# A change to a kernel

A Trainium2 kernel in raw Bass. Each change is traced through the code before it is run; then its result is given, and at the end why.

## The inputs

From the reference program:

~~~python
kernel_name = 'mk_metaformer_d1_conv_nchw768_r4_93a065'
~~~

The reference program's inputs, by name, type and shape:

~~~text
x: float32 [8, 192, 16, 16]
L0_conv_Wq: float32 [192, 192]
L0_conv_Wk: float32 [192, 192]
L0_conv_Wv: float32 [192, 192]
L0_conv_Wb: float32 [192, 12]
L0_conv_Wo: float32 [192, 192]
L0_ffn_gate_w: float32 [8, 192]
L0_ffn_gate_b: float32 [8]
L0_ffn_w_fc: float32 [8, 768, 192]
L0_ffn_b_fc: float32 [8, 768]
L0_ffn_w_proj: float32 [8, 192, 768]
L0_ffn_b_proj: float32 [8, 192]
~~~

## The kernel

This version passes the check below. Parts that the changes do not touch are left out, as marked.

~~~python
from contextlib import ExitStack
import concourse.bass as bass
from concourse import mybir
B, C, L = 8, 192, 256
TP = 128
NT = B * L // TP
H, D, CH = 12, 16, 16
NC = L // CH
HC = C // 2
KVW = 2 * H * D
QBW = H * D + H
E, HID = 8, 768
HB = HID // 128
ID0, MS0, MU0, MP0, BM0, TB0 = 0, 128, 160, 192, 194, 290
WIDE = 2 * TP
# ... lines 16 to 18 left out
NX = B * L // TP
# ... lines 20 to 29 left out
QT, HS = 2, 2
# ... lines 31 to 33 left out
ONE = 1
# ... lines 35 to 37 left out
def program(nc, x, consts, wqkvb, wo, gate, wfc, bias, wproj, out):
    f32, f16 = mybir.dt.float32, mybir.dt.float16
    ALU, ACT, AX = mybir.AluOpType, mybir.ActivationFunctionType, mybir.AxisListType
    ds = bass.ds
    ctx = ExitStack()
    with ctx:
# ... lines 44 to 48 left out
        def sem(name):
            semaphores.append(held_by[0].enter_context(nc.semaphore(name)))
            return semaphores[-1]
        s_cst = sem("s_cst")
        def sem2(name):
            return [sem(f"{name}{u}") for u in range(2)]
# ... lines 55 to 60 left out
        d_x = dram("d_x", (TP, NT, 2 * C), f16)
        d_b = dram("d_b", (2, E * (HID + C)), f16)
        cst = sb("cst", [128, CW])
        ident = cst[:, ID0:ID0 + 128]
        x_sb = sb("x_sb", [128, NT, C])
        r_sb = sb("r_sb", [128, NT, C])
        st_sb = sb("st_sb", [128, NT, 6])
        mean = sb("mean", [128, NT])
        rstd = sb("rstd", [128, NT])
# ... lines 70 to 76 left out
        ps = ctx.enter_context(nc.psum_tensor("ps", [128, 8, 512], f32))
# ... lines 78 to 92 left out
        gth = sb("gth", [HC + 1, 2, E], f16)
        gtl = sb("gtl", [HC + 1, 2, E], f16)
# ... lines 95 to 137 left out
        def load_inverse(eng, c):
            at = c % (NT // QT) * B
            for g in range(HS):
                eng.dma_start(mtc[c % DEEP][:, g * LH:(g + 1) * LH, :].rearrange("p h j -> p (h j)"),
                              inverses[c // (NT // QT)][LP * g + at:LP * g + at + B, :, :, :]
# ... lines 143 to 149 left out
        def eliminate(eng, math, lane_n, lane_m, m, done, first):
            rows, w = CH - 1 - m, m + 1
            pr = prod[:, 0:rows * LH * w].rearrange("p (i h j) -> p i h j", i=rows, h=LH)
# ... lines 153 to 155 left out
            math.tensor_tensor(
                pr, lane_n[:, m + 1:CH, :, m].unsqueeze(3).broadcast_to([128, rows, LH, w]),
                lane_m[:, 0:w, :, m].rearrange("p j h -> p h j").unsqueeze(1).broadcast_to([128, rows, LH, w]),
                ALU.mult).then_inc(done, 1)
            eng.wait_ge(done, first + 2 * m + 1)
            math.tensor_tensor(below, below, pr, ALU.subtract).then_inc(done, 1)
        held_by[0] = early
        PARTS = ((0, 4), (4, NT))
        s_x, s_w, s_wo = sem2("s_x"), sem("s_w"), sem("s_wo")
        s_bn, s_mv, s_sq, s_rs = sem("s_bn"), sem("s_mv"), sem("s_sq"), sem("s_rs")
        s_dv = sem("s_dv")
        s_eps = sem("s_eps")
# ... lines 168 to 173 left out
        def by_constant(eng, *values):
            for value in values:
                if not isinstance(value, int):
                    eng.compute_val(ONE + value)
            eng.wait_ge(s_cst, ONE + 16)
        def norm_statistics(chain, eps_done, lo, hi):
            me, mo = st_sb[:, lo:hi, 1], st_sb[:, lo:hi, 4]
            mn, ta, tb = mean[:, lo:hi], tmpa[:, lo:hi], tmpb[:, lo:hi]
            chain(nc.vector.tensor_tensor(mn, me, mo, ALU.add))
            chain(nc.vector.tensor_scalar(mn, mn, 0.5, None, ALU.mult))
            chain(nc.vector.tensor_tensor(ta, me, mn, ALU.subtract))
# ... lines 185 to 187 left out
        with ExitStack() as mix:
# ... lines 189 to 206 left out
            t_ready, t_added, tT_filled, tT_out = sem("t_ready"), sem("t_added"), sem("tT_filled"), sem("tT_out")
            tT_high, wq_high, wq_low = sem("tT_high"), sem("wq_high"), sem("wq_low")
            kv_done, qb_done, kv_out, qb_out = sem("kv_done"), sem("qb_done"), sem("kv_out"), sem("qb_out")
            sn_done = sem("sn_done")
            sq_done, ss_done, bt_done, rn_done, qn_in = (sem("sq_done"), sem("ss_done"), sem("bt_done"),
                                                         sem("rn_done"), sem("qn_in"))
            kn_done = sem("kn_done")
            kT_filled, qT_filled, kT_out, qT_out = (sem("kT_filled"), sem("qT_filled"), sem("kT_out"),
                                                    sem("qT_out"))
            g_done, g_out, nb_in, n_ready = sem2("g_done"), sem("g_out"), sem("nb_in"), sem2("n_ready")
            st_kv, st_n, st_pt, st_q = sem2("st_kv"), sem2("st_n"), sem2("st_pt"), sem2("st_q")
            pads = sem("pads")
# ... lines 219 to 222 left out
            def batch_steps(eng, step, before_last_two=None):
                with eng.Fori(0, B // 2 - 1) as r:
# ... lines 225 to 228 left out
                step(B - 2, 0, B // 2 - 1, 1)
                step(B - 1, 1, B // 2 - 1, 0)
            s_inv = sem("s_inv")
            ln_ld = sem("ln_ld")
            with nc.Block() as block:
                @block.sync
                def _(sp):
# ... lines 236 to 246 left out
                    def store_kvq(b, u, n):
                        by_constant(sp, b + 1, n + 1)
                        sp.wait_ge(kn_done, ONE + b + 1)
                        sp.dma_start(d_kv[ds(2 * b, 2), :, :].rearrange("t p c -> p t c"),
                                     kvw[u][:, :, :, :].rearrange("p t h d -> p t (h d)")).then_inc(st_kv[u], 16)
                        sp.dma_start(d_q[ds(2 * b, 2), :, :].rearrange("t p c -> p t c"),
                                     qw[u][:, :, :, :].rearrange("p t h d -> p t (h d)")).then_inc(st_q[u], 16)
                    def step(b, u, n, ahead):
                        for j in range(2):
                            if j and ahead:
                                store_kvq(b + 1, 1 - u, n + u)
                            by_constant(sp, b + 1)
                            sp.wait_ge(n_ready[j], ONE + b + 1)
                            sp.dma_start(d_n[ds(2 * b + j, 1), :, :].rearrange("t p c -> (t p) c"),
                                         nw[j][:, :, :, :].rearrange("p a r i -> p (a r i)")).then_inc(st_n[j] if b + 1 < B else end_n, 16)
                            sp.dma_start(d_pt[ds(2 * b + j, 1), :, :].rearrange("t p c -> (t p) c"),
                                         ptw[j][:, :, :, :].rearrange("p a r i -> p (a r i)")).then_inc(st_pt[j] if b + 1 < B else end_p, 16)
                    store_kvq(0, 0, 0)
                    for b in range(B):
                        if b + 1 == B:
# ... lines 267 to 269 left out
                        step(b, b % 2, b // 2, 2 if b + 2 < B else 1 if b + 1 < B else 0)
# ... lines 271 to 280 left out
                    for u in range(2):
                        sp.wait_ge(st_kv[u], ONE + 16 * (B // 2))
                        sp.wait_ge(st_pt[u], ONE + 16 * (B - 1))
                        sp.wait_ge(st_n[u], ONE + 16 * (B - 1))
                        sp.wait_ge(st_q[u], ONE + 16 * (B // 2))
                @block.gpsimd
                def _(pool):
# ... lines 288 to 298 left out
                    def residual(b, u):
                        pool.wait_ge(t_ready, ONE + b + 1)
                        nc.gpsimd.tensor_tensor(r_sb[:, ds(2 * b, 2), :], x_sb[:, ds(2 * b, 2), :],
# ... lines 302 to 327 left out
                    with pool.Fori(0, B // 4) as r:
                        step(2 * r, 0, r, 2)
                        step(2 * r + 1, 1, r, 2)
                    for b in range(B // 2, B):
                        step(b, b % 2, b // 2, 2 if b + 2 < B else 1 if b + 1 < B else 0)
                        inverse(b)
                @block.scalar
                def _(act):
                    act.wait_ge(s_eps, ONE + 2)
                    def deviation(part):
                        lo, hi = PARTS[part]
                        act.wait_ge(s_mv, ONE + part + 1)
                        nc.scalar.activation(rstd[:, lo:hi], tmpa[:, lo:hi], ACT.Sqrt, bias=eps_c[:, 0:1])\
# ... lines 341 to 343 left out
                    nc.scalar.activation(wqh[:, :, :], wqkvb_sb[:, :, :], ACT.Copy, scale=WSCALE)
                    nc.scalar.activation(wqkvb_sb[:, :, :], wqkvb_sb[:, :, :], ACT.Copy, scale=WSCALE).then_inc(wq_high, 1)
                    deviation(0)
                    nc.scalar.activation(early_s[:, 1:2], eps_c[0:1, 0:1], ACT.Silu)
                    def out_tT(b, u):
# ... lines 349 to 351 left out
                        nc.scalar.activation(tTh[u][:, :, :, :].rearrange("p a b n -> p (a b n)"),
                                             ps[0:HC, tT_bank(b), :], ACT.Copy).then_inc(tT_high, 1)
                    def out_kvq(b, u, n, parts=(0, 1)):
                        for j in parts:
# ... lines 356 to 367 left out
                            nc.scalar.activation(beta[:, ds(2 * b + j, 1), :].rearrange("p t h -> p (t h)"),
# ... lines 369 to 375 left out
                    def step(b, u, n, ahead):
                        for j in range(2):
                            act.wait_ge(g_done[j], ONE + b)
                            for k, (filled, taken) in enumerate(((kT_filled, kT_out), (qT_filled, qT_out))):
                                act.wait_ge(filled, ONE + 2 * b + j + 1)
                                nc.scalar.activation(kqT[j][:, :, k, :],
                                                     ps[:, 1 - k, 0:3 * TP].rearrange("p (a n) -> p a n", a=3),
                                                     ACT.Copy).then_inc(taken, 1)
# ... lines 384 to 399 left out
                def _(dve):
# ... lines 401 to 413 left out
                    def inverse_deviation(part):
                        lo, hi = PARTS[part]
                        dve.wait_ge(s_sq, ONE + part + 1)
                        nc.vector.reciprocal(rstd[:, lo:hi], rstd[:, lo:hi]).then_inc(s_rs, 1)
# ... lines 418 to 420 left out
                    nc.vector.tensor_tensor(wql[:, :, :], wqkvb_sb[:, :, :], wqh[:, :, :], ALU.subtract).then_inc(wq_low, 1)
                    inverse_deviation(0)
                    dve.wait_ge(s_cst, ONE + 16)
                    def tokens(b, u):
# ... lines 425 to 427 left out
                        for j in range(2):
                            last = nc.vector.tensor_scalar(tw[u][:, j, :],
                                                           x_sb[:, ds(2 * b + j, 1), :].rearrange("p t c -> p (t c)"),
                                                           mean[:, ds(2 * b + j, 1)], rstd[:, ds(2 * b + j, 1)],
                                                           ALU.subtract, ALU.mult)
                        last.then_inc(t_ready, 1)
                    def low_t(b, u):
# ... lines 435 to 437 left out
                        nc.vector.tensor_tensor(tTl[u][:, :, :, :].rearrange("p a b n -> p (a b n)"),
                                                ps[0:HC, tT_bank(b), :],
                                                tTh[u][:, :, :, :].rearrange("p a b n -> p (a b n)"), ALU.subtract)\
                            .then_inc(tT_out, 1)
                    def sums(b, u):
                        dve.wait_ge(sq_done, ONE + 2 * b + 2)
                        nc.vector.tensor_reduce(ssw[u][:, :, :], sqw[u][:, :, :, :], AX.X, ALU.add).then_inc(ss_done, 1)
                        nc.vector.tensor_scalar(beta[:, ds(2 * b, 2), :], beta[:, ds(2 * b, 2), :], 0.5, 0.5,
# ... lines 446 to 459 left out
                    def scores_out(b, j):
                        scores = ps[:, 4:8, 0:3 * 64].rearrange("p r (a s i) -> p a r s i", a=3, s=2)
# ... lines 462 to 464 left out
                        nc.vector.tensor_tensor(
                            ptw[j][:, :, :, :], scores[:, :, :, 1, :],
                            cst[:, MU0:MU0 + 32].unsqueeze(1).unsqueeze(1).broadcast_to([128, 3, 4, 32]), ALU.mult)
                        nc.vector.tensor_tensor(
                            gm[:, :, :, :], scores[:, :, :, 0, :],
# ... lines 470 to 475 left out
                        nc.vector.tensor_tensor(
                            nw[j][:, :, :, :].rearrange("p a r i -> p (a r) i"),
                            nw[j][:, :, :, :].rearrange("p a r i -> p (a r) i"),
                            beta[:, ds(2 * b + j, 1), :].rearrange("p t h -> p (t h)").unsqueeze(2)
# ... lines 480 to 501 left out
                    for b in range(B):
                        step(b, b % 2, b // 2, 2 if b + 2 < B else 1 if b + 1 < B else 0)
                @block.tensor
                def _(pe):
# ... lines 506 to 511 left out
                    def token_transposes(b, u):
# ... lines 513 to 516 left out
                        for j in range(2):
                            for hf in range(2):
                                q = 2 * j + hf
                                last = nc.tensor.transpose(ps[0:HC, tT_bank(b), q * TP:(q + 1) * TP],
                                                           tw[u][:, j, hf * HC:(hf + 1) * HC], ident)
                        last.then_inc(tT_filled, 1)
                    def products(bank, j, u, first, width):
                        k = 0
                        for hf in range(2):
                            for ts, ws in ((tTh, wqh), (tTl, wqh), (tTh, wql)):
                                last = nc.tensor.matmul(ps[:, bank, 0:width], ts[u][:, j, hf, :],
                                                        ws[:, hf, first:first + width], start=(k == 0), stop=(k == 5))
# ... lines 529 to 537 left out
                    def step(b, u, n, ahead):
# ... lines 539 to 541 left out
                        for j in range(2):
                            for k, (src, filled, taken) in enumerate(((kvw[u], kT_filled, kT_out),
# ... lines 544 to 547 left out
                                for a in range(3):
                                    last = nc.tensor.transpose(
                                        ps[:, 1 - k, a * TP:(a + 1) * TP],
                                        src[:, j, 4 * a:4 * a + 4, :].rearrange("p h d -> p (h d)"), ident)
                                last.then_inc(filled, 1)
                        for j in range(2):
                            by_constant(pe, 2 * b + j + 1, 2 * b + j)
                            pe.wait_ge(kT_out, ONE + 2 * b + j + 1)
                            pe.wait_ge(qT_out, ONE + 2 * b + j + 1)
                            if j:
                                keep_busy(1, 3)
                                by_constant(pe, 2 * b + j)
                            pe.wait_ge(g_out, ONE + 2 * b + j)
                            for a in range(3):
                                for g in range(4):
                                    for q in range(4):
                                        rows, cols = slice(32 * q, 32 * q + D), slice(32 * g, 32 * g + 32)
                                        last = nc.tensor.matmul(ps[cols, 4 + q, 64 * a:64 * a + 64],
                                                                kqT[j][rows, a, 0, cols], kqT[j][rows, a, :, cols],
# ... lines 567 to 570 left out
                        if ahead == 2:
                            project(b + 2, u)
                    token_transposes(0, 0)
                    token_transposes(1, 1)
                    pe.wait_ge(wq_low, ONE + 1)
                    project(0, 0)
                    project(1, 1)
                    keep_busy(4, 8)
                    batch_steps(pe, step)
        with nc.Block() as block:
            @block.sync
            def _(sp):
                numbers = sorted(s.num for s in semaphores[1:])
                assert numbers == list(range(numbers[0], numbers[-1] + 1))
# ... lines 585 to 596 stand in the diff
        keys_in = sem("keys_in")
        s_out, one_rows, g_cols, g_met = sem("s_out"), sem("one_rows"), sem("g_cols"), sem("g_met")
        owner_in, take_in, give_in = sem("owner_in"), sem("take_in"), sem("give_in")
        HG, GW = 3, C // 3
        with ExitStack() as scan:
            def sbs(name, shape, dt=f32):
                return scan.enter_context(nc.sbuf_tensor(name, shape, dt))
            def of(name):
                return ctx.enter_context(nc.semaphore(name))
            mb = [sbs(f"mb{u}", [128, H, 2, CH]) for u in range(2)]
            wx = [sbs(f"wx{u}", [128, HG, 2, GW]) for u in range(2)]
            kx = [sbs(f"kx{u}", [128, HG, 2, GW]) for u in range(2)]
            qx = [sbs(f"qx{u}", [128, HG, 2, GW]) for u in range(2)]
            wT = [sbs(f"wT{u}", [128, HG, TP]) for u in range(2)]
# ... lines 611 to 640 left out
            with nc.Block() as block:
# ... lines 642 to 673 left out
                def _(pool):
# ... lines 675 to 681 left out
                    for c in range(NC):
# ... lines 683 to 689 left out
                        if c == 0:
                            pool.wait_ge(wo_h, 1)
                            nc.gpsimd.tensor_tensor(wol[:, :, :], wo_sb[:, :, :], woh[:, :, :], ALU.subtract)\
# ... lines 693 to 706 left out
                    chain(nc.gpsimd.tensor_copy(gth[:, :, :], gts[:, :, :]))
                    chain(nc.gpsimd.tensor_tensor(gtl[:, :, :], gts[:, :, :], gth[:, :, :], ALU.subtract))
# ... lines 709 to 714 left out
                    chain(nc.gpsimd.tensor_tensor(bql[:, :], bq[:, :], bqh[:, :], ALU.subtract))
                    chain(nc.gpsimd.tensor_copy(ident16[:, :], ident))
# ... lines 717 to 719 left out
                def _(dve):
# ... lines 721 to 733 left out
                    def expert_low(i):
# ... lines 735 to 739 left out
                        if i % 2 == 0:
                            dve.wait_ge(fs_hi, 4 * e + 2)
                            nc.vector.scalar_tensor_tensor(w_up[3][:, e, :], fc[:, 0:HID], WSCALE, w_up[0][:, e, :],
                                                           ALU.mult, ALU.subtract).then_inc(fs_lo, 1)
                        else:
                            dve.wait_ge(fs_hi, 4 * e + 4)
                            nc.vector.scalar_tensor_tensor(w_up[4][0:64, e, :], fc[0:64, HID:2 * HID], WSCALE,
                                                           w_up[1][0:64, e, :], ALU.mult, ALU.subtract).then_inc(fs_lo, 1)
                            nc.vector.scalar_tensor_tensor(pjl[:, e, :], pj, WSCALE, pjh[:, e, :],
                                                           ALU.mult, ALU.subtract).then_inc(fs_lo, 1)
                    def o_low(c):
# ... lines 751 to 753 left out
                        nc.vector.tensor_tensor(oTl[c % 2][:, :, :].rearrange("p a n -> p (a n)"), ps[0:HC, 7, 0:2 * TP],
                                                oTh[c % 2][:, :, :].rearrange("p a n -> p (a n)"), ALU.subtract)\
                            .then_inc(ol_done, 1)
                    def y_in(c):
                        dve.wait_ge(y_done, c + 1)
                        nc.vector.scalar_tensor_tensor(r_sb[:, c, :], ps[:, 7, 2 * TP:2 * TP + C], 1.0 / WSCALE, r_sb[:, c, :],
                                                       ALU.mult, ALU.add).then_inc(y_out, 1)
                        dve.wait_ge(y_out, c + 1)
                        nc.vector.bn_stats(st_sb[:, c, :], r_sb[:, c, :]).then_inc(bn_done, 1)
# ... lines 763 to 765 left out
                    for c in range(NC):
# ... lines 767 to 771 left out
                        nc.vector.tensor_tensor(uo[u][:, :], ub[u][:, :, :].rearrange("p h d -> p (h d)"), ps[:, 5, 0:C],
                                                ALU.subtract).then_inc(u_done, 1)
# ... lines 774 to 802 left out
                    nc.vector.reciprocal(rstd[:, :], rstd[:, :]).then_inc(sq2, 1)
                    dve.wait_ge(sq2, 2)
                @block.scalar
                def _(act):
                    def w_in(c):
# ... lines 808 to 812 left out
                        for a in range(2):
                            last = nc.scalar.activation(wx[u][:, :, a, :].rearrange("p g (h d) -> p g h d", d=D),
                                                        both[:, 0, :, :, :], ACT.Copy, scale=cst[:, MP0 + a:MP0 + a + 1])
# ... lines 816 to 818 left out
                        nc.scalar.activation(ub[u][:, :, :].rearrange("p (g h) d -> p g h d", g=HG), both[:, 1, :, :, :],
                                             ACT.Copy).then_inc(ub_done, 1)
                    def spread_q(c):
# ... lines 822 to 825 left out
                        for a in range(2):
                            last = nc.scalar.activation(qx[u][:, :, a, :].rearrange("p g (h d) -> p g h d", d=D),
                                                        qt[v][:, :, :].rearrange("p (g h) d -> p g h d", g=HG), ACT.Copy,
                                                        scale=cst[:, MP0 + a:MP0 + a + 1])
                        last.then_inc(qx_done, 1)
                    def spread_k(c):
# ... lines 832 to 835 left out
                        for a in range(2):
                            last = nc.scalar.activation(kx[u][:, :, a, :].rearrange("p g (h d) -> p g h d", d=D),
                                                        kvt[v][:, :, 0:D].rearrange("p (g h) d -> p g h d", g=HG), ACT.Copy,
                                                        scale=cst[:, MP0 + a:MP0 + a + 1])
                        last.then_inc(kx_done, 1)
                    def w_turned(c):
# ... lines 842 to 844 left out
                        nc.scalar.activation(wT[c % 2][:, :, :].rearrange("p g n -> p (g n)"), ps[:, 6, 0:HG * TP], ACT.Copy)\
                            .then_inc(w_out, 1)
                    def q_turned(c):
# ... lines 848 to 850 left out
                        nc.scalar.activation(qT[c % 2][:, :, :].rearrange("p g n -> p (g n)"), ps[:, 6, 0:HG * TP], ACT.Copy)\
                            .then_inc(q_out, 1)
                    def o_high(c):
# ... lines 854 to 856 left out
                        nc.scalar.activation(oTh[c % 2][:, :, :].rearrange("p a n -> p (a n)"), ps[0:HC, 7, 0:2 * TP],
                                             ACT.Copy).then_inc(oh_done, 1)
                    def o_in(c):
# ... lines 860 to 862 left out
                        nc.scalar.activation(ow[c % 2][:, :], ps[:, 5, C:2 * C], ACT.Copy).then_inc(ow_done, 1)
                    def expert_high(i):
                        e = i // 2
                        fc, pj = rows_of(e)
                        if i % 2 == 0:
# ... lines 868 to 871 left out
                            for k in range(2):
                                nc.scalar.activation(w_up[k][:, e, :], fc[:, k * HID:(k + 1) * HID], ACT.Copy,
                                                     scale=WSCALE).then_inc(fs_hi, 1)
                        else:
                            if e == STAGED:
                                act.wait_ge(fs_lo, 3 * STAGED)
                            nc.scalar.activation(w_up[2][:, e, :], fc[:, 2 * HID:3 * HID], ACT.Copy, scale=WSCALE)\
                                .then_inc(fs_hi, 1)
                            nc.scalar.activation(pjh[:, e, :], pj, ACT.Copy, scale=WSCALE).then_inc(fs_hi, 1)
                    nc.scalar.activation(woh[:, :, :], wo_sb[:, :, :], ACT.Copy, scale=WSCALE)
                    nc.scalar.activation(wo_sb[:, :, :], wo_sb[:, :, :], ACT.Copy, scale=WSCALE).then_inc(wo_h, 1)
# ... lines 883 to 905 left out
                    nc.scalar.activation(rstd[:, :], tmpa[:, :], ACT.Sqrt, bias=eps_c[:, 1:2]).then_inc(sq2, 1)
                @block.tensor
                def _(pe):
                    def first(c):
                        return isinstance(c, int) and c == 0
                    def by_constant(*values):
                        for value in values:
                            if not isinstance(value, int):
                                pe.compute_val(value)
                        pe.wait_ge(s_cst, ONE + 16)
                    def w_and_u(c, u, n):
                        by_constant(c + 1, 16 * (n + 1), c)
# ... lines 918 to 922 left out
                        for h in range(H):
                            for g in range(4):
                                rows = slice(32 * g, 32 * g + 32)
                                last = nc.tensor.matmul(ps[rows, 4, 32 * h:32 * h + 32],
                                                        mb[u][rows, h, :, :].rearrange("p c i -> p (c i)"),
                                                        kvt[u][rows, h, :], start=True, stop=True)
                        last.then_inc(wy_done, 1)
                    def turn(src, done):
                        for g in range(HG):
                            last = nc.tensor.transpose(ps[:, 6, g * TP:(g + 1) * TP],
                                                       src[:, g, :, :].rearrange("p a n -> p (a n)"), ident)
# ... lines 934 to 943 left out
                    def w_state(c, u, n):
# ... lines 945 to 948 left out
                        for g in range(HG):
                            for bb in range(4):
                                rows = slice(32 * bb, 32 * bb + 32)
                                last = nc.tensor.matmul(ps[rows, 5, g * GW:(g + 1) * GW], wT[u][:, g, rows],
                                                        s_sb[u][:, bb, g, :], start=True, stop=True)
                        last.then_inc(ws_done, 1)
                    def k_u(c, u, n):
                        pe.wait_ge(u_done, c + 1)
                        pe.wait_ge(kx_done, c + 1)
                        for g in range(HG):
                            for bb in range(4):
                                rows = slice(32 * bb, 32 * bb + 32)
                                last = nc.tensor.matmul(state[:, bb, g * GW:(g + 1) * GW],
                                                        kx[u][rows, g, :, :].rearrange("p a n -> p (a n)"),
                                                        uo[u][rows, g * GW:(g + 1) * GW],
                                                        start=False, stop=False, skip_group_check=True)
                        last.then_inc(ku_done, 1)
                    def output(c, u, n):
# ... lines 967 to 970 left out
                        for g in range(HG):
                            for bb in range(4):
                                rows = slice(32 * bb, 32 * bb + 32)
                                nc.tensor.matmul(ps[rows, 5, C + g * GW:C + (g + 1) * GW], qT[u][:, g, rows],
                                                 s_sb[u][:, bb, g, :], start=False, stop=False, skip_group_check=True)
                        by_constant(16 * (n + 1))
                        pe.wait_ge(ld_p[u], 16 * (n + 1))
                        for h in range(H):
                            for w in range(4):
                                rows = slice(32 * w, 32 * w + 32)
                                last = nc.tensor.matmul(ps[rows, 5, C + D * h:C + D * h + D], pt[u][rows, h, :],
                                                        uo[u][rows, D * h:D * h + D], start=False, stop=False,
                                                        skip_group_check=True)
                        last.then_inc(o_done, 1)
                    def turn_o(c, u, n):
# ... lines 986 to 988 left out
                        for hf in range(2):
                            last = nc.tensor.transpose(ps[0:HC, 7, hf * TP:(hf + 1) * TP],
                                                       ow[u][:, hf * HC:(hf + 1) * HC], ident)
                        last.then_inc(o_t, 1)
                    def project(c, u, n):
# ... lines 994 to 997 left out
                        for hf in range(2):
                            for os, ws in ((oTh, woh), (oTl, woh), (oTh, wol)):
                                last = nc.tensor.matmul(ps[:, 7, 2 * TP:2 * TP + C], os[u][:, hf, :], ws[:, hf, :],
# ... lines 1001 to 1023 left out
                    def keep_busy(n):
                        for _ in range(n):
                            nc.tensor.matmul(ps[:, 7, 0:TP], ident, ident, start=True, stop=True)
# ... lines 1027 to 1033 left out
                    with pe.Fori(1, NC // 2 - 1) as r:
# ... lines 1035 to 1038 left out
                    turn_o(NC - 1, 1, NC // 2 - 1)
                    project(NC - 1, 1, NC // 2 - 1)
        bridge.close()
        g_high = sb("g_high", [128, 2, NT], f16)
        g_low = sb("g_low", [128, 2, NT], f16)
        by_slot = sb("by_slot", [128, 2, ST])
        slot_gate = sb("slot_gate", [128, ST])
        of_tile = [sb(f"of_tile{k}", [128, NT, 4, ST], f16) for k in range(2)]
        in_tile = [x_sb[:, :, :].rearrange("p t c -> p (t c)")[:, k * NT * TP // 2:(k + 1) * NT * TP // 2].bitcast(f16)
                   .rearrange("p (t i) -> p t i", t=NT) for k in range(2)]
        route = ctx.enter_context(ExitStack())
        def sbr(name, shape, dt=f32):
            return route.enter_context(nc.sbuf_tensor(name, shape, dt))
        lows = sbr("lows", [128, 2, NT], f16)
        highs = sbr("highs", [128, 2, NT], f16)
# ... lines 1054 to 1063 stand in the diff
        keys = sbr("keys", [128, 2, NT, E])
        taken = sbr("taken", [128, NT, E], f16)
        key = sbr("key", [128, NT, E])
        pos = sbr("pos", [128, NT, E])
        top = [sbr(f"top{k}", [128, NT]) for k in range(2)]
        kmax = sbr("kmax", [128, NT])
        load = sbr("load", [128, E])
        more = sbr("more", [128, E, NX])
        blocks = sbr("blocks", [128, E])
        items = sbr("items", [128, 2, E])
        before = sbr("before", [128, 2, E, E])
        ahead = sbr("ahead", [128, 2, E])
        total = sbr("total", [128, 3])
        lone = sbr("lone", [128, E])
        limit = sbr("limit", [128, E])
        base = sbr("base", [128, E])
        ends = sbr("ends", [128, E])
        shift = sbr("shift", [128, E])
        beyond = sbr("beyond", [128, NT, E])
        owned = [sbr(f"owned{k}", [128, E]) for k in range(3)]
        owner_f = sbr("owner_f", [128, 1])
        slot_f = sbr("slot_f", [128, 2, NT])
        slots = sbr("slots", [128, 2, NT], u32)
        def route_sync(sp):
            for k, part in enumerate((bqh, bql)):
                sp.dma_start(d_b[k:k + 1, 0:E * HID].rearrange("a (q n) -> (a q) n", q=64), part[:, 0:E * HID // 64])\
# ... lines 1090 to 1135 stand in the diff
                ins.then_inc(s_rt, 1)
                dve.wait_ge(s_rt, ONE + count[0])
            def wide(ap):
                return ap.unsqueeze(2).broadcast_to([128, NT, E])
            first = cst[:, TB0:TB0 + E].unsqueeze(1).broadcast_to([128, NT, E])
            for k in range(2):
                chain(nc.vector.tensor_reduce(top[k][:, :], sc[:, :, :], AX.X, ALU.max))
                chain(nc.vector.tensor_tensor(key[:, :, :], sc[:, :, :], wide(top[k][:, :]), ALU.is_equal))
                chain(nc.vector.tensor_tensor(key[:, :, :], key[:, :, :], first, ALU.mult))
                chain(nc.vector.tensor_reduce(kmax[:, :], key[:, :, :], AX.X, ALU.max))
                chain(nc.vector.tensor_tensor(sel[k], key[:, :, :], wide(kmax[:, :]), ALU.is_equal))
                if k == 0:
                    chain(nc.vector.scalar_tensor_tensor(sc[:, :, :], sel[0], -1e30, sc[:, :, :],
                                                         ALU.mult, ALU.add))
            nc.vector.tensor_tensor(taken[:, :, :], sel[0], sel[1], ALU.add).then_inc(tk_done, 1)
            nc.vector.tensor_tensor(gates[:, 1, :], top[1][:, :], top[0][:, :], ALU.subtract).then_inc(ex_in, 1)
# ... lines 1152 to 1175 left out
            chain(nc.vector.scalar_tensor_tensor(shift[:, :], lone[:, :], float(TP), ends[:, :], ALU.mult, ALU.subtract))
# ... lines 1177 to 1200 left out
            nc.vector.scalar_tensor_tensor(owned[2][:, :], lone[:, :], unit, items[:, 1, :], ALU.is_equal, ALU.mult)
            chain(nc.vector.tensor_tensor(owned[0][:, :], owned[0][:, :], owned[1][:, :], ALU.subtract))
            chain(nc.vector.tensor_tensor(owned[0][:, :], owned[0][:, :], owned[2][:, :], ALU.add))
            chain(nc.vector.tensor_tensor(owned[0][:, :], owned[0][:, :], cst[:, IO0:IO0 + E], ALU.mult))
            chain(nc.vector.tensor_reduce(owner_f[:, :], owned[0][:, :], AX.X, ALU.add))
            nc.vector.tensor_copy(owner[:, :], owner_f[:, :]).then_inc(owner_in, 1)
            dve.wait_ge(ex_done, ONE + 1)
            chain(nc.vector.tensor_scalar(gates[:, 0, :], gates[:, 1, :], 1.0, None, ALU.add))
            chain(nc.vector.reciprocal(gates[:, 0, :], gates[:, 0, :]))
            chain(nc.vector.tensor_tensor(gates[:, 1, :], gates[:, 1, :], gates[:, 0, :], ALU.mult))
            dve.wait_ge(met_part, ONE + 2)
            chain(nc.vector.tensor_copy(met[:, :], ps[:, 6, 0:ST]))
            nc.vector.tensor_scalar(take[:, :], met[:, :], 1.0, 0.0, ALU.subtract, ALU.max).then_inc(take_in, 1)
            chain(nc.vector.scalar_tensor_tensor(free[:, :], met[:, :], 0.0, cst[:, DM0:DM0 + ST],
# ... lines 1215 to 1265 stand in the diff
            for d in range(1, NT):
                nc.tensor.matmul(ps[:, 4, d * E:NT * E], ones[:, :], flat[:, 0:(NT - d) * E], start=False,
                                 stop=(d == NT - 1), skip_group_check=True)
            for t in range(NT):
                last = nc.tensor.matmul(ps[:, 5, 0:E], ones[:, :], taken[:, t, :], start=(t == 0),
                                        stop=(t == NT - 1))
            last.then_inc(rk_done, 1)
            for k in range(2):
                pe.wait_ge(hot, ONE + 2 * k + 2)
                for t in range(NT):
                    last = nc.tensor.matmul(ps[:, 6, 0:ST], in_tile[k][:, t, :], of_tile[k][:, t, CI, :],
                                            start=(k == 0 and t == 0), stop=(k == 1 and t == NT - 1),
                                            skip_group_check=True)
                last.then_inc(met_part, 1)
# ... lines 1280 to 1287 left out
        xs = [sb(f"xs{u}", [128, 3 * WIDE], f16) for u in range(2)]
# ... lines 1289 to 1296 left out
        with nc.Block() as block:
# ... lines 1298 to 1301 left out
            def _(pe):
                def transposes(s):
# ... lines 1304 to 1307 left out
                    for half in range(len(units(s))):
                        for k in range(3):
                            at = k * width(s) + half * TP
                            last = nc.tensor.transpose(turned[:, at:at + TP], row[b][:, half, k * TP:(k + 1) * TP],
                                                       ident16[:, :])
                    last.then_inc(xs_t, 1)
                def up(s, e):
# ... lines 1315 to 1319 left out
                    w = [t[0:66 if k == 4 else 128, ds(e, 1), :].rearrange("p e n -> p (e n)") for k, t in enumerate(w_up)]
                    for m in range(HB):
                        for k in range(5):
                            n = width(s)
                            x = xb[u][:, 0:n] if k == 4 else xs[u][:, (k % 3) * n:(k % 3 + 1) * n]
# ... lines 1325 to 1328 left out
                def down(s, e):
                    u = s % 2
                    ph, pl, bias = (t[:, ds(e, 1), :].rearrange("p e n -> p (e n)") for t in (pjh, pjl, bpw))
# ... lines 1332 to 1337 left out
                    for m in range(HB):
                        if m % 2 == 0:
                            pe.wait_ge(hl_done, ONE + NP * s + m // 2 + 1)
                        for k, (hs, ws) in enumerate(((hh, ph), (hl, ph), (hh, pl))):
                            for half in range(halves):
                                at = (m % 2) * width(s) + half * TP
                                last = nc.tensor.matmul(y[half], hs[u][:, m // 2, at:at + TP],
# ... lines 1345 to 1374 left out
            def _(act):
                def bias_rows(s):
                    act.wait_ge(xs_in, ONE + s + 1)
                    nc.scalar.activation(xb[s % 2][0:64, 0:width(s)], xs[s % 2][0:64, width(s):2 * width(s)], ACT.Copy).then_inc(xb_in, 1)
# ... lines 1379 to 1393 left out
            def _(dve):
                def rows_in(s):
# ... lines 1396 to 1398 left out
                    nc.vector.tensor_copy(xs[s % 2][:, 0:3 * width(s)], turned[:, 0:3 * width(s)]).then_inc(xs_in, 1)
# ... lines 1400 to 1402 left out
                nc.vector.scalar_tensor_tensor(g_low[:, :, :], gates[:, :, :], GSCALE, g_high[:, :, :],
                                               ALU.mult, ALU.subtract).then_inc(g_cols, 1)
                dve.wait_ge(g_cols, ONE + 2)
                for k in range(2):
                    for at, g in enumerate((g_high, g_low)):
                        nc.vector.tensor_tensor(of_tile[k][:, :, GH + at, :], of_tile[k][:, :, CK, :],
# ... lines 1409 to 1418 left out
                for s in range(SL):
                    u, n = s % 2, 2 * width(s)
                    for i in range(NP):
# ... lines 1422 to 1426 left out
                        nc.vector.tensor_tensor(hl[u][:, i, 0:n], hw[u][:, i, 0:n], hh[u][:, i, 0:n], ALU.subtract)\
                            .then_inc(hl_done, 1)
                    if s + 2 < SL:
                        rows_in(s + 2)
                    dve.wait_ge(dn_done, ONE + s + 1)
                    if s >= YB:
                        dve.wait_ge(s_ysc[s % YB], rows_of_ring(s - YB, YB))
                    for half, at in enumerate(units(s)):
                        nc.vector.tensor_scalar(yo[s % YB][:, half, :], ps[:, 6, half * C:(half + 1) * C],
                                                slot_gate[:, at:at + 1], None, ALU.mult).then_inc(yo_done, 1)
            @block.gpsimd
            def _(pool):
                def gather(s):
                    for half, at in enumerate(units(s)):
                        nc.gpsimd.indirect_dma_start(row[s % RB][:, half, :], None, d_x.rearrange("p t c -> (p t) c"),
# ... lines 1442 to 1449 stand in the diff
                for s in range(SL):
                    if s + RB < SL:
                        pool.wait_ge(xs_t, ONE + s + 1)
                        gather(s + RB)
                    if s == 0:
                        pool.wait_ge(give_in, ONE + 1)
                        pool.wait_ge(s_out, ONE + 16)
                    else:
                        pool.wait_ge(s_ysc[(s - 1) % YB], rows_of_ring(s - 1, YB))
                    for half, at in enumerate(units(s)):
                        pool.wait_ge(yo_done, ONE + at + 1)
                        nc.gpsimd.indirect_dma_start(out, bass.IndirectOffsetOnAxis(ap=give[:, at:at + 1], axis=0),
                                                     yo[s % YB][:, half, :], None, compute_op=ALU.add)\
                            .then_inc(s_ysc[s % YB], 16)
# ... lines 1464 to 1470 left out
    same = par[:, None] == (col // CH)[None]
# ... lines 1472 to 1487 left out
def kernel(**inputs):
# ... lines 1489 to 1502 left out
    tokens = a["x"].reshape(B, C, NC, CH).transpose(2, 0, 3, 1).reshape(NT, TP, C)
# ... lines 1504 to 1521 left out
    o = r.results[0]["out"][:TP * NT].reshape(B, CH, NT, C).transpose(0, 3, 2, 1)
    return np.ascontiguousarray(o).reshape(B, C, 16, 16)
~~~

## The check

Each version is built for the chip and then run in the instruction-level simulator with its race detector on. The run must end, and the outputs must be finite and agree with the reference within bounds. A version can fail by a data race, a semaphore race, a deadlock, NaN or inf, wrong values, a read of memory that it has not written, or a refusal by the build. The simulator fills memory that was never written with NaN and refuses most reads of bytes that still belong to an earlier tile. The race detector takes semaphore waits and drains, with what follows from them, as order. Queue order serves between TensorE's matmuls and transposes, except in the row-tile case below; on another engine it does not order a compute instruction's write after an earlier compute instruction's read, whatever the distance. It also counts as data races, when nothing orders them, two engines on one PSUM bank and 32-partition quadrant, reads included; two matmuls from different row tiles of one tiling mode into one bank and quadrant; and two Pool instructions in which different Q7 cores both read or both write the same 16 partitions, the cores being counted from each operand's start partition. A wait on an engine's compute instruction covers its earlier compute instructions. Most reads of SBUF or PSUM bytes last written under another tensor's name are refused, padding included.

## Change 1, to the kernel above

~~~diff
--- before.py
+++ after.py
@@ -585,12 +585,13 @@
                 sp.sem_clear(range(numbers[0], numbers[-1] + 1))
         early.close()
         held_by[0] = ctx
-        st_x = [sem(f"st_x{u}") for u in range(4)]
+        GB = 3
+        st_x = [sem(f"st_x{u}") for u in range(GB)]
         s_rt, ex_in, ex_done, s_bp = sem("s_rt"), sem("ex_in"), sem("ex_done"), sem("s_bp")
         tk_done, rk_done, hot, met_part = sem("tk_done"), sem("rk_done"), sem("hot"), sem("met_part")
         xw_done, x_t, xh_done, xl_done, sc_done, sc_out, r16_high, r16_done = (
-            [sem(f"{name}{u}") for u in range(4)]
-            for name in ("xw_done", "x_t", "xh_done", "xl_done", "sc_done", "sc_out", "r16_high", "r16_done"))
+            sem("xw_done"), sem("x_t"), sem("xh_done"), sem("xl_done"), sem("sc_done"), sem("sc_out"), sem("r16_high"),
+            sem("r16_done"))
         xs_t, xs_in, xb_in, fc_done, hw_done, hh_done, hl_done, dn_done, yo_done = (
             sem("xs_t"), sem("xs_in"), sem("xb_in"), sem("fc_done"), sem("hw_done"), sem("hh_done"), sem("hl_done"), sem("dn_done"),
             sem("yo_done"))
@@ -1054,10 +1055,10 @@
         part_u = [sbr(f"part_u{k}", [128, 2, NT], u32) for k in range(2)]
         met = sbr("met", [128, ST])
         free = sbr("free", [128, ST])
-        x16 = [sbr(f"x16{u}", [128, 2 * C], f16) for u in range(4)]
-        xh = [sbr(f"xh{u}", [HC + 1, 2, TP], f16) for u in range(4)]
-        xl = [sbr(f"xl{u}", [HC + 1, 2, TP], f16) for u in range(4)]
-        xw = [sbr(f"xw{u}", [128, C]) for u in range(4)]
+        x16 = [sbr(f"x16{u}", [128, 2, 2 * C], f16) for u in range(GB)]
+        xh = [sbr(f"xh{u}", [HC + 1, 2, 2, TP], f16) for u in range(GB)]
+        xl = [sbr(f"xl{u}", [HC + 1, 2, 2, TP], f16) for u in range(GB)]
+        xw = [sbr(f"xw{u}", [128, 2, C]) for u in range(GB)]
         sc = sbr("sc", [128, NT, E])
         sels = sbr("sels", [128, 2, NT, E])
         sel = [sels[:, k, :, :] for k in range(2)]
@@ -1090,46 +1091,45 @@
                     .then_inc(s_bp, 16)
                 sp.dma_start(d_b[k:k + 1, E * HID:E * (HID + C)].rearrange("a (q n) -> (a q) n", q=64),
                              part[:, E * HID // 64:E * (HID + C) // 64]).then_inc(s_bp, 16)
-            with sp.Fori(0, B // 2) as r:
-                for u in range(4):
-                    by_constant(sp, r + 1)
-                    sp.wait_ge(r16_done[u], ONE + r + 1)
-                    sp.dma_start(d_x[:, ds(4 * r + u, 1), :].rearrange("p t c -> p (t c)"), x16[u][:, :])\
-                        .then_inc(st_x[u], 16)
+            for p in range(B):
+                sp.wait_ge(r16_done, ONE + p + 1)
+                sp.dma_start(d_x[:, 2 * p:2 * p + 2, :], x16[p % GB][:, :, :]).then_inc(st_x[p % GB], 16)
             sp.wait_ge(s_bp, ONE + 64)
             sp.dma_start(w_up[4][64:66, :, :].rearrange("p e n -> p (e n)"), d_b[:, 0:E * HID]).then_inc(s_bp, 16)
             sp.dma_start(bpw[:, :, :].rearrange("p e n -> p (e n)"), d_b[:, E * HID:E * (HID + C)]).then_inc(s_bp, 16)
             sp.dma_start(out[0:TP * NT, :].rearrange("(p t) c -> p (t c)", t=NT),
                          r_sb[:, :, :].rearrange("p t c -> p (t c)")).then_inc(s_out, 16)
         def route_vector(dve):
-            def normed(r):
-                for u in range(4):
-                    t = 4 * r + u
-                    dve.wait_ge(x_t[u], ONE + r)
-                    dve.wait_ge(r16_done[u], ONE + r)
-                    nc.vector.tensor_scalar(xw[u][:, :],
-                                            r_sb[:, ds(t, 1), :].rearrange("p t c -> p (t c)"),
-                                            mean[:, ds(t, 1)], rstd[:, ds(t, 1)], ALU.subtract, ALU.mult)\
-                        .then_inc(xw_done[u], 1)
-            def low_halves(r):
-                for u in range(4):
-                    dve.wait_ge(xh_done[u], ONE + r + 1)
-                    nc.vector.tensor_tensor(xl[u][0:HC, :, :],
-                                            ps[0:HC, u, 0:2 * TP].rearrange("p (h n) -> p h n", h=2),
-                                            xh[u][0:HC, :, :], ALU.subtract).then_inc(xl_done[u], 1)
-            def gated(r):
-                for u in range(4):
-                    dve.wait_ge(sc_done[u], ONE + r + 1)
-                    nc.vector.tensor_copy(sc[:, ds(4 * r + u, 1), :].rearrange("p t e -> p (t e)"),
-                                          ps[:, 4 + u, 0:E]).then_inc(sc_out[u], 1)
+            def normed(p):
+                if p >= GB:
+                    dve.wait_ge(x_t, ONE + p - GB + 1)
+                    dve.wait_ge(r16_done, ONE + p - GB + 1)
+                for j in range(2):
+                    t = 2 * p + j
+                    last = nc.vector.tensor_scalar(xw[p % GB][:, j, :], r_sb[:, t, :], mean[:, t:t + 1], rstd[:, t:t + 1],
+                                                   ALU.subtract, ALU.mult)
+                last.then_inc(xw_done, 1)
+            def low_halves(p):
+                dve.wait_ge(xh_done, ONE + p + 1)
+                if p >= GB:
+                    dve.wait_ge(sc_done, ONE + p - GB + 1)
+                nc.vector.tensor_tensor(xl[p % GB][0:HC, :, :, :].rearrange("c h j n -> c (h j n)"), ps[0:HC, p % 4, :],
+                                        xh[p % GB][0:HC, :, :, :].rearrange("c h j n -> c (h j n)"), ALU.subtract)\
+                    .then_inc(xl_done, 1)
+            def gated(p):
+                dve.wait_ge(sc_done, ONE + p + 1)
+                nc.vector.tensor_copy(sc[:, 2 * p:2 * p + 2, :].rearrange("p t e -> p (t e)"), ps[:, 4 + p % 4, 0:2 * E])\
+                    .then_inc(sc_out, 1)
             normed(0)
-            for r in range(B // 2):
-                low_halves(r)
-                if r + 1 < B // 2:
-                    normed(r + 1)
-                gated(r)
-            for u in range(4):
-                dve.wait_ge(sc_out[u], ONE + B // 2)
+            normed(1)
+            for p in range(B):
+                low_halves(p)
+                if p + 2 < B:
+                    normed(p + 2)
+                if p:
+                    gated(p - 1)
+            gated(B - 1)
+            dve.wait_ge(sc_out, ONE + B)
             count = [0]
             def chain(ins):
                 count[0] += 1
@@ -1215,51 +1215,55 @@
                                                  ALU.is_equal, ALU.mult))
             nc.vector.scalar_tensor_tensor(give[:, :], met[:, :], 1.0, free[:, :], ALU.subtract, ALU.add).then_inc(give_in, 1)
         def route_gpsimd(pool):
-            for u in range(4):
-                nc.gpsimd.memset(xh[u][HC:HC + 1, :, :], 1.0).then_inc(one_rows, 1)
-                nc.gpsimd.memset(xl[u][HC:HC + 1, :, :], 0.0).then_inc(one_rows, 1)
-            pool.wait_ge(one_rows, ONE + 8)
-            with pool.Fori(0, B // 2) as r:
-                for u in range(4):
-                    by_constant(pool, r + 1)
-                    pool.wait_ge(r16_high[u], ONE + r + 1)
-                    nc.gpsimd.tensor_tensor(x16[u][:, C:2 * C], xw[u][:, :], x16[u][:, 0:C], ALU.subtract)\
-                        .then_inc(r16_done[u], 1)
+            for u in range(GB):
+                nc.gpsimd.memset(xh[u][HC:HC + 1, :, :, :], 1.0).then_inc(one_rows, 1)
+                nc.gpsimd.memset(xl[u][HC:HC + 1, :, :, :], 0.0).then_inc(one_rows, 1)
+            for p in range(B):
+                pool.wait_ge(r16_high, ONE + p + 1)
+                nc.gpsimd.tensor_tensor(x16[p % GB][:, :, C:2 * C], xw[p % GB][:, :, :], x16[p % GB][:, :, 0:C],
+                                        ALU.subtract).then_inc(r16_done, 1)
         def route_scalar(act):
-            with act.Fori(0, B // 2) as r:
-                for u in range(4):
-                    act.wait_ge(xw_done[u], ONE + r + 1)
-                    act.wait_ge(st_x[u], ONE + 16 * r)
-                    nc.scalar.activation(x16[u][:, 0:C], xw[u][:, :], ACT.Copy).then_inc(r16_high[u], 1)
-                for u in range(4):
-                    t = 4 * r + u
-                    act.wait_ge(x_t[u], ONE + r + 1)
-                    act.wait_ge(sc_done[u], ONE + r)
-                    nc.scalar.activation(xh[u][0:HC, :, :],
-                                         ps[0:HC, u, 0:2 * TP].rearrange("p (h n) -> p h n", h=2), ACT.Copy)\
-                        .then_inc(xh_done[u], 1)
+            for p in range(B):
+                act.wait_ge(xw_done, ONE + p + 1)
+                if p >= GB:
+                    act.wait_ge(st_x[p % GB], ONE + 16 * (p // GB))
+                nc.scalar.activation(x16[p % GB][:, :, 0:C], xw[p % GB][:, :, :], ACT.Copy).then_inc(r16_high, 1)
+                act.wait_ge(x_t, ONE + p + 1)
+                if p >= GB:
+                    act.wait_ge(sc_done, ONE + p - GB + 1)
+                nc.scalar.activation(xh[p % GB][0:HC, :, :, :].rearrange("c h j n -> c (h j n)"), ps[0:HC, p % 4, :],
+                                     ACT.Copy).then_inc(xh_done, 1)
             act.wait_ge(ex_in, ONE + 1)
             nc.scalar.activation(gates[:, 1, :], gates[:, 1, :], ACT.Exp).then_inc(ex_done, 1)
         def route_tensor(pe):
-            pe.wait_ge(one_rows, ONE + 8)
-            with pe.Fori(0, B // 2) as r:
-                for u in range(4):
-                    pe.wait_ge(xw_done[u], ONE + r + 1)
-                    pe.wait_ge(xl_done[u], ONE + r)
-                    for hf in range(2):
-                        last = nc.tensor.transpose(ps[0:HC, u, hf * TP:(hf + 1) * TP],
-                                                   xw[u][:, hf * HC:(hf + 1) * HC], ident)
-                    last.then_inc(x_t[u], 1)
-                for u in range(4):
-                    pe.wait_ge(xl_done[u], ONE + r + 1)
-                    pe.wait_ge(sc_out[u], ONE + r)
+            def turned_rows(p):
+                pe.wait_ge(xw_done, ONE + p + 1)
+                if p >= 4:
+                    pe.wait_ge(xl_done, ONE + p - 3)
+                for hf in range(2):
+                    for j in range(2):
+                        at = (2 * hf + j) * TP
+                        last = nc.tensor.transpose(ps[0:HC, p % 4, at:at + TP], xw[p % GB][:, j, hf * HC:(hf + 1) * HC], ident)
+                last.then_inc(x_t, 1)
+            def scores(p):
+                pe.wait_ge(xl_done, ONE + p + 1)
+                if p == 0:
+                    pe.wait_ge(one_rows, ONE + 2 * GB)
+                if p >= 4:
+                    pe.wait_ge(sc_out, ONE + p - 3)
+                for j in range(2):
                     k = 0
                     for hf in range(2):
-                        for xs, gs in ((xh, gth), (xh, gtl), (xl, gth)):
-                            last = nc.tensor.matmul(ps[:, 4 + u, 0:E], xs[u][0:HC + hf, hf, :],
+                        for rows, gs in ((xh, gth), (xh, gtl), (xl, gth)):
+                            last = nc.tensor.matmul(ps[:, 4 + p % 4, j * E:(j + 1) * E], rows[p % GB][0:HC + hf, hf, j, :],
                                                     gs[0:HC + hf, hf, :], start=(k == 0), stop=(k == 5))
                             k += 1
-                    last.then_inc(sc_done[u], 1)
+                last.then_inc(sc_done, 1)
+            turned_rows(0)
+            for p in range(B):
+                if p + 1 < B:
+                    turned_rows(p + 1)
+                scores(p)
             pe.wait_ge(tk_done, ONE + 1)
             flat = taken[:, :, :].rearrange("p t e -> p (t e)")
             nc.tensor.matmul(ps[:, 4, 0:NT * E], tri[:, :], flat, start=True, stop=False, skip_group_check=True)
@@ -1442,8 +1446,8 @@
                                                      bass.IndirectOffsetOnAxis(ap=take[:, at:at + 1], axis=0))\
                             .then_inc(rw_ld[s % RB], 16)
                 route_gpsimd(pool)
-                for u in range(4):
-                    pool.wait_ge(st_x[u], ONE + 16 * (B // 2))
+                for u in range(GB):
+                    pool.wait_ge(st_x[u], ONE + 16 * len(range(u, B, GB)))
                 pool.wait_ge(take_in, ONE + 1)
                 for s in range(RB):
                     gather(s)
~~~

### Trace

1. Hunks in order.
- Semaphores: `st_x` goes from 4 to `GB = 3`; `xw_done`, `x_t`, `xh_done`, `xl_done`, `sc_done`, `sc_out`, `r16_high`, `r16_done` become single counters.
- Buffers: `x16`, `xh`, `xl`, `xw` become rings of 3, each slot holding two tiles.
- `route_sync`: 8 unrolled stores of `x16[p % 3]` into `d_x[:, 2p:2p+2, :]`.
- `route_vector`: new `normed`, `low_halves`, `gated` and a new order; banks `p % 4` and `4 + p % 4`.
- `route_gpsimd`: 6 memsets, `pool.wait_ge(one_rows, ONE + 8)` removed, unrolled loop.
- `route_scalar`: unrolled loop with waits under `p >= GB`.
- `route_tensor`: `turned_rows` and `scores`; the `one_rows` wait moves into `scores(0)`.
- Expert block on Pool: final waits on `st_x[u]`.

2. Semaphore base. The old code waits `ONE + r` at r = 0 before any increment, so each semaphore starts at 1, and `ONE + n` means n increments. The lines that preset them are left out. Each new counter has one incrementing engine and rises once per p, so count p+1 names step p. `one_rows` gets 2·3 = 6 increments and PE waits `ONE + 6`, the full count.

3. `st_x`. Stores per slot: u=0 has p=0,3,6; u=1 has 1,4,7; u=2 has 2,5. Final waits are 48, 48, 32, matching `len(range(u, 8, 3))` = 3, 3, 2. Can two stores be in flight on one semaphore? Store 3 needs `r16_done` 4, which needs `r16_high` 4, which ACT issues after `st_x[0] >= ONE + 16`. Store 0 has landed by then. At p=6 the wait is 32, at p=7 `st_x[1]` 32: both full counts.

4. Shapes. The PSUM view `ps[0:96, p % 4, :]` has 512 columns; `xh[..][0:96]` flattened is 2·2·128 = 512. Transposes write at `(2*hf + j)*128`, which is h-major then j, the order of `"c h j n -> c (h j n)"`. The matmul reads `[0:HC + hf, hf, j, :]`, which is tile 2p+j, half hf. Scores land at columns `j*8..j*8+8`, and `gated` copies 16 columns into `sc[:, 2p:2p+2, :]` in (t e) order. `d_x[:, 2p:2p+2, :]` is [128, 2, 384], as is `x16`. Pool touches only SBUF, with all operands starting at partition 0.

5. Two accumulation groups in one bank. Group j=0 runs k=0..5 to its stop before j=1 starts. The Trainium skill, "PSUM — Partial Sum Buffer", states that a first matmul clears the written bits of the bank and not the data, and that matmuls complete in program order. Group 0's sums therefore stay readable. The four fp32 transposes each overwrite their own columns.

6. Row tiles. K is 96 for hf=0 and 97 for hf=1, both starting at partition 0, so both use row position 0 and no second row tile writes the bank.

7. `xw[p % 3]`. Its readers at step p−3 are PE (`x_t`), ACT (`r16_high`) and Pool (`r16_done`). `normed(3)` waits `x_t` 1 and `r16_done` 1; Pool step 0 waited on `r16_high` 1, which covers ACT's read. `normed(7)` waits for count 5, step 4, slot 1. The overwrite is ordered on all three readers. `xw_done` sits on the second `tensor_scalar`, and a wait on it covers the first.

8. `x16[p % 3]`. ACT writes `0:C` after `xw_done` p+1 and store p−3, and that store followed `r16_done` p−2, so Pool's earlier read is covered. Pool writes `C:2C` after `r16_high` p+1, which follows store p−3. Pool steps p−3 and p are ordered through that same chain. SP reads after `r16_done` p+1.

9. `xh` and `xl`. ACT's write of `xh[0]` at p=3 waits `sc_done` 1. Does that cover DVE's read of `xh[0]` in `low_halves(0)`? `scores(0)` waited `xl_done` 1, so it does. DVE's write of `xl[0]` at p=3 waits `sc_done` 1 directly. Row 96 is written only by the memsets and read only by the matmuls with hf=1, after `pe.wait_ge(one_rows, ONE + 2 * GB)`.

10. The removed Pool wait. The memsets cover partition 96 of `xh` and `xl`; the following `tensor_tensor` covers `x16` and `xw`, so no bytes are shared. The rule on Q7 cores counts from each operand's start partition. A memset starting at 96 is served by core 0, while `tensor_tensor` writes partitions 96..111 with core 6. Is that pair left unordered? Step 0 waits only `r16_high` 1, which comes from ACT through DVE and has no link to `one_rows`. Steps 1 and 2 need `r16_high` 2 and 3. ACT reaches these after `x_t` waits only, and `turned_rows(1)` precedes `scores(0)` on PE, so step 1 has no link either. As worded, the rule names two Pool instructions in which different cores both write the same 16 partitions, and it does not require the same bytes. The Trainium skill, "GPSIMD Engine Reference", states that consecutive Pool instructions are no barrier between cores. The old line `pool.wait_ge(one_rows, ONE + 8)` stood on Pool itself, where no data dependency called for it, since PE had its own wait. Its only visible use was to separate these writes. The suspicion does not close: core 0 and core 6 write partitions 96..111 with nothing between them.

11. Banks 0..3. PE writes bank p%4, ACT reads after `x_t` p+1, DVE reads after `xh_done` p+1, and PE at p=4 waits `xl_done` 1. The three engines take turns. Banks 4..7: `gated(p)` follows `sc_done` p+1, and `scores(4)` waits `sc_out` 1. The later `tri` matmul into bank 4 follows `tk_done`, which follows `sc_out` 8.

12. Progress. DVE runs n0, n1, l0, n2, l1, n3, g0, l2, n4, g1. PE runs t0, t1, s0, t2, s1. l0 needs ACT step 0, which needs t0, which needs n0. n3 needs t0 and Pool step 0. t3 needs n3, issued after l1. s4 needs g0, which is early. l3 needs s0. At the end t7 needs n7 (after l5) and `xl_done` 4; s7 needs l7 and g3. Every wait points backward, so no cycle forms.

13. Space. Per partition the old slots total 4·(768+512+512+768) = 10240 bytes and the new 3·5120 = 15360 bytes, 5 KiB more. The total cannot be formed from the printed lines.

14. Weighing. Counts, indices, ring reuse and bank turns all close on quoted waits. The open item among the orders is step 10: the memsets at partition 96 and the first `nc.gpsimd.tensor_tensor` lost the only wait that ordered them, and the missing order holds on every schedule. If the detector also demanded overlapping bytes the version would pass, but the stated rule and the purpose of the deleted line point the other way. The forecast is a data race on Pool at p = 0.

Verdict before the run: it fails with a data race (chance of passing: 36 in 100).

### Result

The version failed with a data race.

~~~text
RaceCondition: Serialization hazard (Pool instruction with Q7 core 0 writing SBUF partitions 96-111 then Pool instruction with Q7 core 6 writing SBUF partitions 96-111): the earlier instruction is Pool instruction #198 and engine Pool is only synchronized with Pool instructions through #192 when the current instruction issues; two Q7 cores both reading, or both writing, the same 16 SBUF partitions at the same time can corrupt data and hang the Pool engine (seen on trn2 hardware). Make the Pool engine wait for the earlier instruction's completion before it issues the current one.
Earlier instruction:
I-10280 :  PL Memset out=[dt.float16@xl2_set+49152:[[512, 1], [1, 512]]] mode=Const constant=0  update:S[one_rows]++1
Current instruction:
I-10282 :  PL TensorTensor wait:S[r16_high]>=2 out=[dt.float16@x160_set+192:[[768, 128], [384, 2], [1, 192]]] in=[dt.float32@xw0_set:[[384, 128], [1, 384]], dt.float16@x160_set:[[768, 128], [384, 2], [1, 192]]] op=AluOpType.subtract  update:S[r16_done]++1
~~~

## Trying a fix

Step 10 found it: the sixth memset, on `xl2`, is #198, and step 0's `tensor_tensor`, waiting `r16_high` for 2, knows Pool only through #192, so all six memsets are uncovered. Pool needs its wait back, at the new count `ONE + 2 * GB`.

~~~diff
--- before.py
+++ after.py
@@ -1219,4 +1219,5 @@
                 nc.gpsimd.memset(xh[u][HC:HC + 1, :, :, :], 1.0).then_inc(one_rows, 1)
                 nc.gpsimd.memset(xl[u][HC:HC + 1, :, :, :], 0.0).then_inc(one_rows, 1)
+            pool.wait_ge(one_rows, ONE + 2 * GB)
             for p in range(B):
                 pool.wait_ge(r16_high, ONE + p + 1)
~~~

The six memsets raise `one_rows` from 1 to 7, which is `ONE + 2 * GB`, so the wait covers all of them before core 6 writes. It depends only on earlier Pool work and can add no cycle. The later `tensor_tensor` steps all start at partition 0 and keep one core per partition group. What remains is a second fault hidden by the first, at an unprinted line. Chance of passing: 88 in 100.

The patched version passed the check.

The run confirms that the restored `one_rows` wait removes this race, and the check found no second fault behind it. The patch cures the fault. It gives up the overlap of the memsets with Pool's first subtraction, and nothing else of the change. PE's wait in `scores(0)` is still needed, since its `xl_done` wait does not lead back to the memsets.

## Why change 1 failed

The rule comes from the check and the message: in two Pool instructions that no wait or drain orders, different Q7 cores may not both read or both write the same 16 partitions, even in different tensors. The original kernel was protected by `pool.wait_ge(one_rows, ONE + 8)`, which the change deleted.

No chip run is shown. The message reports that such writes can corrupt data and hang the Pool engine, as seen on trn2.

The trace in hindsight. The forecast was right, and step 10 decided it.

One phrase in step 10 is false: "after `x_t` waits only". ACT also waits on `xw_done` 2 and 3 before raising `r16_high` at steps 1 and 2; neither leads to `one_rows`, so the finding stands. Step 4's "with all operands starting at partition 0" is also false: Pool's memsets start at partition 96, as step 10 itself says.

"Served by core 0" rested on the check's counting. Step 2 inferred the base of 1 with the preset lines left out. The wait `r16_high>=2` only repeats `ONE + 1` and does not show the base, but with `one_rows` starting at 0 its six increments would not reach the patched wait for 7, and the patched version ended.

The result settles step 14's doubt: shared bytes are not required. The failed version already settles step 13: it was built and run as far as the race, so the 15360 bytes fit.

To carry over. When a change deletes a Pool wait that leads back to earlier Pool instructions, compare the start partitions of the Pool reads, and those of the Pool writes, before and after it. A write starting at partition 96 followed by a 128-partition write needs that wait, even when the tensors differ, unless another wait or a drain gives the same order.
